# A change to a kernel

A Trainium2 kernel in raw Bass. Each change is traced through the code before it is run; then its result is given, and at the end why.

## The inputs

From the reference program:

~~~python
kernel_name = 'mk_metaformer_d1_conv_nhwc256_r4_9af472'
~~~

The reference program's inputs, by name, type and shape:

~~~text
x: float32 [2, 32, 32, 64]
L0_conv_W_prep: float32 [64, 1280]
L0_conv_b_prep: float32 [1280]
L0_conv_intrinsic: float32 [8, 15, 15, 65]
L0_conv_W_fin: float32 [256, 64]
L0_conv_b_fin: float32 [64]
L0_ffn_Wr: float32 [64, 8]
L0_ffn_br: float32 [8]
L0_ffn_ln_g: float32 [8, 64]
L0_ffn_ln_b: float32 [8, 64]
L0_ffn_W1: float32 [8, 64, 256]
L0_ffn_b1: float32 [8, 256]
L0_ffn_W2: float32 [8, 256, 64]
L0_ffn_b2: float32 [8, 64]
~~~

## The kernel

This version passes the check below. Parts that the changes do not touch are left out, as marked.

~~~python
from contextlib import ExitStack
import concourse.bass as bass
from concourse import mybir
F32 = mybir.dt.float32
F32R = mybir.dt.float32r
I32 = mybir.dt.int32
BF16 = mybir.dt.bfloat16
ALU = mybir.AluOpType
ACT = mybir.ActivationFunctionType
AX = mybir.AxisListType
P = 128
C = 64
NH, HD = 8, 32
WH = 8
WT = WH * WH
NW = 32
NPAIR = NW // 2
NG = NPAIR // 4
TOK = NW * WT
SIDE = 2 * WH - 1
NREL = SIDE * SIDE
# ... lines 22 to 28 stand in the diff
    for j in range(NG):
        plan += [(("xt", j), j, 1), (("xc", j), 4 + j, 1)]
    def prep(c, n):
        return [(("bd", c, n), 4 + n, 1 if c else 2)]
    for n in range(4):
        plan += prep(0, n)
    for s in range(NG):
        plan += [(("k", g, s), (2 * s + g) % 4, 1) for g in range(2)]
    for n in range(4):
# ... lines 38 to 44 stand in the diff
        plan += [(u, b, r) for u, b, r in pe_steps(step)]
    return plan
def pe_steps(t):
    s = []
    if t < NPAIR:
        if t == 0:
            s.append((("v", 0), 6, 1))
        s.append((("score", t), t % 2, 1))
        if t + 1 < NPAIR:
            s.append((("v", t + 1), 6, 1))
    if 1 <= t <= NPAIR:
        s.append((("o", t - 1), 2 + (t - 1) % 2, 1))
    if 2 <= t <= NPAIR + 1 and (t - 2) % 4 == 3:
# ... lines 58 to 90 stand in the diff
    return s
def metaformer_kernel(nc, x, W_prep, b_prep, rel, rel0, W_fin, b_fin, Wr, br, ln_g, ln_b, W1, b1,
                      W2, b2, out):
    before, at_fill, at_drain = {}, {}, {}
    fills, drains = [0] * 8, [0] * 8
    open_part = {}
    for use, bank, readers in make_plan():
        if readers == 0:
            if bank not in open_part:
                open_part[bank] = drains[bank]
            before[use] = (bank, open_part[bank])
            continue
        before[use] = (bank, open_part.pop(bank, drains[bank]))
        fills[bank] += 1
        drains[bank] += readers
        at_fill[use], at_drain[use] = (bank, fills[bank]), (bank, drains[bank])
    with ExitStack() as ctx:
        sem = lambda name: ctx.enter_context(nc.semaphore(name))
        bank_filled = [sem(f"bank{b}_filled") for b in range(8)]
        bank_drained = [sem(f"bank{b}_drained") for b in range(8)]
        PS = [ctx.enter_context(nc.psum_tensor(f"PS{b}", [P, 512], F32)) for b in range(8)]
        def filled(*use):
            return bank_filled[at_fill[use][0]], at_fill[use][1]
        def drained(*use):
            return bank_drained[at_drain[use][0]], at_drain[use][1]
# ... lines 116 to 118 left out
        def sb(name, shape, dt=F32, at=None):
            size = 2 if dt == BF16 else 4
            for n in shape[1:]:
                size *= n
            size = -(-size // 32) * 32
            where = at if at is not None else cursor
            t = nc.alloc_sbuf_tensor_at(name, shape, dt, offset=where[0])
            where[0] += size
            return t
        XR = sb("XR", [P, NPAIR, C])
        W2s = sb("W2s", [P, 16, C])
        KT = sb("KT", [P, 2, TOK])
        XC = sb("XC", [P, TOK], F32R)
        WVH = sb("WVH", [P, 256], F32R)
        WVL = sb("WVL", [P, 256], F32R)
# ... lines 134 to 156 stand in the diff
        tm_at = [cursor[0]]
        TM = sb("TM", [P, P, WT])
        bd_at = [[cursor[0]], [cursor[0] + 32768]]
# ... lines 160 to 165 stand in the diff
        W1E = sb("W1E", [C, NE * HID], at=tn_at)
        BFB = sb("BFB", [P, C], at=tn_at)
        RB = sb("RB", [NH, NREL], at=tn_at)
        EB = sb("EB", [NH, WH, SIDE, WH], at=tn_at)
# ... lines 170 to 172 left out
        XS = sb("XS", [P, NW, WT], F32R, at=r_at)
        ab_at = [r_at[0]]
        PM = sb("PM", [P, 2, WH, SIDE, WH], at=r_at)
        BI = sb("BI", [P, 4, WT], at=r_at)
        STG = [sb(f"STG{n}", [P, 2, 1024], at=r_at) for n in range(2)]
        late = [region]
        OR = sb("OR", [P, 8, 4, 2, HD + 1], at=late)
        ON = sb("ON", [P, 4, 2, 4, HD], at=late)
        ONT = sb("ONT", [P, 4, 2, P], at=late)
        VA = sb("VA", [P, 4, 4, 2], at=late)
        VB = sb("VB", [P, 4, 4, 2], at=late)
        RSC = sb("RSC", [P, 4, 4, 2], at=late)
        PX = sb("PX", [P, 4, NE], at=late)
        M1 = sb("M1", [P, 4], at=late)
        M2 = sb("M2", [P, 4], at=late)
        G3 = sb("G3", [P, 4, 3, NE], BF16, at=late)
# ... lines 189 to 191 left out
        BV = [sb(f"BV{n}", [P, NH, 2, HD + 1], at=ab_at) for n in range(3)]
        rest = [ab_at[0]]
        SSB = sb("SSB", [P, 512], at=rest)
        ZT = sb("ZT", [C, 512], at=rest)
        LG = sb("LG", [P, 4, NE], at=rest)
# ... lines 197 to 203 stand in the diff
        W1L = sb("W1L", [P, NE * HID], F32R, at=bd_at[0])
        X2 = sb("X2", [P, TOK], F32R, at=bd_at[0])
        W1R = sb("W1R", [P, 4, HID], at=bd_at[0])
        GT = sb("GT", [24, TOK], BF16, at=bd_at[0])
        HR = [sb(f"HR{n}", [P, 512], at=bd_at[1]) for n in range(4)]
        GB = [sb(f"GB{n}", [P, 512], at=bd_at[1]) for n in range(2)]
        AC = [sb(f"AC{n}", [P, 512], at=bd_at[1]) for n in range(2)]
        GM = sb("GM", [P, 512], at=bd_at[1])
        scratch = nc.dram_tensor("bias_rows", [NH, WH, SIDE * WH], F32).ap()
# ... lines 213 to 220 left out
        bias_out = sem("bias_out")
        bias_in = sem("bias_in")
# ... lines 223 to 228 left out
        bd_zeroed = sem("bd_zeroed")
        bv_zeroed = sem("bv_zeroed")
        pm_ready = sem("pm_ready")
        pn_ready = sem("pn_ready")
# ... lines 233 to 238 stand in the diff
        bd_in = [sem(f"bd_in{n}") for n in range(2)]
        xn_ready = sem("xn_ready")
        xhi_ready = sem("xhi_ready")
        sq_ready = sem("sq_ready")
        on_ready = sem("on_ready")
        z_ready = sem("z_ready")
        z2_ready = sem("z2_ready")
        x2hi_ready = sem("x2hi_ready")
        lg_ready = sem("lg_ready")
# ... lines 248 to 254 left out
        b1p_ready = sem("b1p_ready")
# ... lines 256 to 259 left out
        def _(sp):
            for j in range(NG):
                sp.dma_start(XR[:, 4 * j:4 * j + 4, :], x[:, 4 * j:4 * j + 4, :]).then_inc(x_in[j], 16)
            sp.dma_start(WS[0:C, :], W_prep).then_inc(wprep_in, 16)
            sp.dma_start(WS[C:P, :], W_prep).then_inc(wprep_in, 16)
            sp.dma_start(W1E[:, :].rearrange("p (e h) -> p e h", e=NE), W1).then_inc(w1e_in, 16)
            sp.dma_start(B1[:, :], b1).then_inc(b1_in, 16)
            sp.dma_start(REL[:, :, :, :], rel).then_inc(rel_in, 16)
            for dst, src in ((BP[:, :], b_prep),
                             (B2[:, :], b2), (LNG[0:C, :], ln_g), (LNG[C:P, :], ln_g),
                             (BFB[:, :], b_fin.partition_broadcast(P)),
                             (BRB[:, :], br.partition_broadcast(P)), (WRs[:, :], Wr),
                             (WF[:, :, :], W_fin), (W2s[:, :, :], W2)):
                sp.dma_start(dst, src).then_inc(small_in, 16)
            sp.wait_ge(bias_rows, 1)
# ... lines 275 to 284 stand in the diff
                    sp.wait_ge(*drained("bd", c, n))
                if c == 1:
                    sp.wait_ge(bd_zeroed, 2)
                else:
                    sp.wait_ge(*filled("t", 8 * (c - 2) + 7))
                for h in range(4):
                    r = slice(HD * h, HD * h + HD)
                    sp.dma_start(BD[c % 2][r, :, h, :], STG[c % 2][r, :, :]).then_inc(bd_in[c % 2], 16)
            sp.wait_ge(*filled("score", NPAIR // 2 - 1))
            for half in range(2):
                if half:
                    sp.wait_ge(w1l_ready, 4)
                for d in range(2):
                    sp.dma_start(W1R[d * C:d * C + C, :, :], W1[:, 4 * half:4 * half + 4, :]).then_inc(w1r_in, 16)
            for j in range(NG):
                sp.wait_ge(*drained("out", j))
                sp.dma_start(out[:, 4 * j:4 * j + 4, :], XR[:, 4 * j:4 * j + 4, :]).then_inc(result_out, 16)
# ... lines 302 to 304 left out
        def _(pool):
            n = [0]
            def step(ins):
                n[0] += 1
                ins.then_inc(pool_step, 1)
                pool.wait_ge(pool_step, n[0])
            pool.dma_start(LNB[:, :], ln_b).then_inc(lnb_in, 16)
            pool.dma_start(RB[:, :], rel0).then_inc(rel0_in, 16)
# ... lines 313 to 318 stand in the diff
            pool.wait_ge(consts_ready, 1)
            pool.tensor_tensor(CEN[:, :], CEN[:, :], IDN[:, :], ALU.add).then_inc(consts_ready, 1)
            pool.memset(BD[0][:, :, :, :], 0.0).then_inc(bd_zeroed, 1)
            pool.memset(BD[1][:, :, :, :], 0.0).then_inc(bd_zeroed, 1)
            pool.wait_ge(rel_in, 16)
            for ij in range(WH):
                src = REL[:, 1, :, :].rearrange("p g (r c) -> p g r c", c=SIDE)
                pool.tensor_copy(PM[:, :, ij, :, :], src[:, :, :, WH - 1 - ij:2 * WH - 1 - ij]).then_inc(pm_ready, 1)
# ... lines 327 to 335 left out
            for part in range(3):
                step(pool.affine_select(out=sel, in_=sel, compare_op=ALU.not_equal, fill=1.0, base=-NE * part,
                                        pattern=[[-2, 4], [-1, 2], [0, C]], channel_multiplier=1))
            step(pool.memset(TRI[:, :, :], 1.0))
            step(pool.affine_select(out=TRI[:, :, :], in_=TRI[:, :, :], compare_op=ALU.is_gt, fill=0.0, base=0,
                                    pattern=[[1, NE], [-1, NE]], channel_multiplier=0))
# ... lines 342 to 344 left out
            for m, v in enumerate(BV):
                if m == 2:
                    pool.wait_ge(*moved(5))
                step(pool.memset(v[:, :, :, :], 0.0))
# ... lines 349 to 354 stand in the diff
                bank, count = before[use]
                if count:
                    pe.wait_ge(bank_drained[bank], count)
                return PS[bank]
            def end(ins, *use):
                ins.then_inc(bank_filled[at_fill[use][0]], 1)
# ... lines 361 to 363 left out
            for e in range(NE):
                for c in range(2):
                    m = nc.tensor.matmul(ps[:, 2 * e + c:2 * e + c + 1], W1E[:, e * HID + c * P:e * HID + c * P + P],
                                         LNB[:, e:e + 1], start=True, stop=True)
# ... lines 368 to 390 left out
            def prep(c, n):
                g, s = divmod(n, 2)
                half = c % 2
# ... lines 394 to 428 left out
            for c in range(4):
                if c == 2:
                    pe.wait_ge(pm_ready, WH)
# ... lines 432 to 439 left out
            def score(t):
# ... lines 441 to 451 left out
                for g in range(2):
                    for w in range(2):
                        lo = (2 * t + w) * WT
                        lq = lo % 1024
                        dst = ps[w * C:w * C + C, :].rearrange("p (h g o) -> p h g o", h=4, g=2)[:, :, g, :]
# ... lines 457 to 459 left out
            def weighted(t):
                pe.wait_ge(*drained("score", t))
                pe.wait_ge(*drained("v", t))
                ps = begin("o", t)
                for h in range(4):
                    for g in range(2):
                        dst = ps[g * C:g * C + C, h * 66:h * 66 + 66]
# ... lines 467 to 470 left out
            def squares(t):
                q = t % 4
                pe.wait_ge(sq_ready, t + 1)
                last = q == 3
                ps = begin("ss", t // 4) if last else begin("ss part", t)
                m = nc.tensor.matmul(ps[32 * q:32 * q + 32, :], ONES2[:, :], SQ[t % 2][:, :], start=True, stop=True)
                m.then_inc(bank_filled[4] if last else sq_used, 1)
# ... lines 478 to 496 left out
            for t in range(LAG + 4 * NG + 2):
                for use, _, _ in pe_steps(t):
                    kind, a = use[0], use[1]
                    if kind == "v":
                        if a == 0:
                            pe.wait_ge(wvh_ready, 1)
                            pe.wait_ge(wvl_ready, 1)
# ... lines 504 to 523 left out
                    elif kind == "on":
                        half = use[2]
                        pe.wait_ge(on_ready, 4 * a + 2 * half + 2)
# ... lines 527 to 533 left out
                    elif kind == "y":
                        if a == 0:
                            pe.wait_ge(small_in, 16 * N_SMALL)
                        pe.wait_ge(*drained("on", a, 1))
# ... lines 538 to 543 left out
                    elif kind == "zt":
                        pe.wait_ge(z_ready, a + 1)
# ... lines 546 to 549 left out
                    elif kind == "lg":
                        pe.wait_ge(*drained("zt", a))
# ... lines 552 to 556 left out
                    elif kind == "x2":
                        pe.wait_ge(z2_ready, a + 1)
# ... lines 559 to 571 left out
                    elif kind == "gb":
                        if a % 4 == 0:
                            pe.wait_ge(*drained("gt", a // 4))
# ... lines 575 to 577 left out
                    elif kind == "h":
                        if a == 0:
                            pe.wait_ge(w1h_ready, NE)
                            pe.wait_ge(w1l_ready, NE)
                        if a % 16 == 0:
                            pe.wait_ge(*drained("x2", a // 16))
# ... lines 584 to 597 left out
        def spread_first(engine, add, heads):
            engine.wait_ge(bd_zeroed, 1)
            for n in range(4):
                g, s = divmod(n, 2)
                engine.wait_ge(*filled("bd", 0, n))
                for h in heads:
                    r = slice(HD * h, HD * h + HD)
                    dst = token_order(0, BD[0][r, g, h, :])[:, 16 * s:16 * s + 16, :]
                    last = add(dst, PS[4 + n][r, :].rearrange("p (w o) -> p w o", w=16),
                               BP[r, 2 * KINDS[0] + g:2 * KINDS[0] + g + 1])
                last.then_inc(bank_drained[4 + n], 1)
        def stage(engine, add, c, n):
            g, s = divmod(n, 2)
            if c >= 3:
                engine.wait_ge(*moved(c - 2))
            engine.wait_ge(*filled("bd", c, n))
            bias = BP[:, 2 * KINDS[c] + g:2 * KINDS[c] + g + 1]
            if KINDS[c] == Q:
                last = add(STG[c % 2][:, g, 512 * s:512 * s + 512], PS[4 + n][:, :], bias)
            else:
# ... lines 618 to 623 stand in the diff
            def act_spread(dst, src, bias):
                return A(dst, src, ACT.Identity, bias=bias)
            act.wait_ge(wprep_in, 32)
            A(WHI[:, :], WS[:, 0:V * 256], ACT.Copy).then_inc(whi_ready, 1)
            for j in range(NG):
                act.wait_ge(*filled("xt", j))
                A(XS[:, 8 * j:8 * j + 8, :].rearrange("p w o -> p (w o)"), PS[j][:, :],
                  ACT.Copy).then_inc(xhi_ready, 1)
                act.wait_ge(*filled("xc", j))
                A(XC[:, 512 * j:512 * j + 512], PS[4 + j][:, :], ACT.Copy).then_inc(xchi_ready, 1)
            act.wait_ge(small_in, 16 * N_SMALL)
            spread_first(act, act_spread, range(2))
            for s in range(NG):
                for g in range(2):
                    act.wait_ge(*filled("k", g, s))
                    b = (2 * s + g) % 4
                    A(KT[:, g, 512 * s:512 * s + 512], PS[b][:, :], ACT.Identity,
                      bias=BP[:, 2 * K_ + g:2 * K_ + g + 1]).then_inc(bank_drained[b], 1)
            for n in range(0, 4, 2):
                stage(act, act_spread, 1, n)
# ... lines 644 to 656 stand in the diff
                ep = u % 4
                c, d = divmod(r, 2)
                col = 2 * (2 * ep + d) + c
                act.wait_ge(*filled("h", n))
                if n >= 4:
                    u0, c0 = divmod(n // 2 - 2, 2)
                    if c0:
                        act.wait_ge(*filled("e", u0))
                    else:
                        act.wait_ge(down_done, u0 + 1)
                b = n % 3
                A(HR[n % 4][:, :], PS[b][:, :], ACT.Gelu, bias=B1P[:, col:col + 1]).then_inc(bank_drained[b], 1)
            for t in range(LAG + 4 * NG):
                if t < NPAIR:
                    for tv in ([0, 1] if t == 0 else [t + 1]):
# ... lines 672 to 678 left out
                        for w in range(2):
                            last = A(BV[tv % 3][w * C:w * C + C, :, w, 0:HD],
                                     PS[6][w * C:w * C + C, 0:256].rearrange("p (h d) -> p h d", h=NH), ACT.Copy)
                        last.then_inc(bank_drained[6], 1)
                        if t == 0 and tv == 0:
                            continue
                    act.wait_ge(*drained("score", t))
                    if t >= 2 and (t - 2) % 4 == 3:
                        act.wait_ge(*filled("ss", (t - 2) // 4))
                    elif t >= 2:
                        act.wait_ge(sq_used, t - 1 - (t - 1) // 4)
                    A(SQ[t % 2][:, :], SR[t % 3][:, :], ACT.Square).then_inc(sq_ready, 1)
                if 1 <= t <= NPAIR:
                    a = t - 1
# ... lines 693 to 699 stand in the diff
                if 5 <= t and (t - 5) % 4 == 0 and (t - 5) // 4 < NG:
                    j = (t - 5) // 4
                    if j >= 1:
                        act.wait_ge(*filled("st", j - 1))
                    else:
# ... lines 705 to 757 stand in the diff
            def step(ins):
                n[0] += 1
                ins.then_inc(dve_step, 1)
                dve.wait_ge(dve_step, n[0])
            V_ = nc.vector
            def inverse_root(y, v, work):
                step(V_.tensor_scalar(y.bitcast(I32), v.bitcast(I32), -0.5, float(0x5F3759DF), ALU.mult, ALU.add))
                for _ in range(3):
                    step(V_.scalar_tensor_tensor(out=work, in0=y, scalar=-0.5, in1=y, op0=ALU.mult, op1=ALU.mult))
                    step(V_.tensor_tensor(work, work, v, ALU.mult))
                    step(V_.scalar_tensor_tensor(out=y, in0=work, scalar=1.5, in1=y, op0=ALU.add, op1=ALU.mult))
            def moments(xin, j):
                for q in range(4):
                    last = V_.bn_stats(BNS[:, q, :], xin[:, q, :])
# ... lines 772 to 803 stand in the diff
            V_.tensor_tensor(B1P[:, :], PS[7][:, 0:16], B1[:, :], ALU.add).then_inc(bank_drained[7], 1)
            for j in range(NG):
                dve.wait_ge(xhi_ready, j + 1)
                lo = XS[C:P, 8 * j:8 * j + 8, :].rearrange("p w o -> p (w o)")
                V_.tensor_tensor(lo, PS[j][C:P, :], lo.bitcast(F32), ALU.subtract).then_inc(bank_drained[j], 1)
            for j in range(NG):
                dve.wait_ge(xchi_ready, j + 1)
                lo = XC[C:P, 512 * j:512 * j + 512]
                V_.tensor_tensor(lo, PS[4 + j][C:P, :], lo.bitcast(F32), ALU.subtract).then_inc(bank_drained[4 + j], 1)
            dve.wait_ge(rel_in, 16)
            for oj in range(WH):
                src = REL[:, 0, :, ::-1].rearrange("p g (y c) -> p g y c", c=SIDE)
                last = V_.tensor_copy(PN[:, :, oj, :, :], src[:, :, :, WH - 1 - oj:2 * WH - 1 - oj])
            last.then_inc(pn_ready, 1)
            dve.wait_ge(small_in, 16 * N_SMALL)
            V_.tensor_tensor(XR[:, :, :], XR[:, :, :], BFB[:, :].unsqueeze(1).to_broadcast([P, NPAIR, C]),
                             ALU.add).then_inc(b1p_ready, 1)
            def dve_spread(dst, src, bias):
                return V_.tensor_scalar(dst, src, bias, None, ALU.add)
            spread_first(dve, dve_spread, range(2, 4))
            for nn in range(1, 4, 2):
# ... lines 825 to 847 stand in the diff
                u = t - LAG - 2
                if 0 <= u < 4 * NG:
                    j, ep = divmod(u, 4)
                    if ep == 0 and j >= 2:
                        dve.wait_ge(*filled("out", j - 2))
                    dve.wait_ge(*drained("gb", u))
# ... lines 854 to 857 left out
                    dst = AC[j % 2] if ep == 0 else GM
                    ins = V_.scalar_tensor_tensor(out=dst[:, :], in0=PS[b][:, :], scalar=B2[:, ep:ep + 1],
                                                  in1=GB[u % 2][:, :], op0=ALU.add, op1=ALU.mult)
                    ins.then_inc(bank_drained[b], 1)
                    if ep:
                        dve.wait_ge(*drained("e", u))
                        V_.tensor_tensor(AC[j % 2][:, :], AC[j % 2][:, :], GM[:, :], ALU.add).then_inc(gate_done, 1)
                j, r = divmod(t - LAG - 6, 4)
                if r == 0 and 0 <= j < NG:
                    y = XR[:, 4 * j:4 * j + 4, :]
                    dve.wait_ge(*filled("out", j))
                    V_.tensor_tensor(y, PS[6][:, 0:256].rearrange("p (q c) -> p q c", q=4), y,
                                     ALU.add).then_inc(bank_drained[6], 1)
                if t < NPAIR:
# ... lines 872 to 875 left out
                        dve.wait_ge(*filled("o", t - 3))
                        dve.wait_ge(sq_ready, t - 2)
                    dve.wait_ge(*filled("score", t))
# ... lines 879 to 886 stand in the diff
                                            in1=W1H[:, cols].bitcast(F32), op0=ALU.mult,
                                            op1=ALU.subtract).then_inc(w1l_ready, 1)
                j, r = divmod(t - 6, 4)
# ... lines 890 to 966 stand in the diff
                    step(V_.tensor_tensor(PR[:, :, :], PR[:, :, :], M2[:, :].unsqueeze(2).to_broadcast([P, 4, NE]),
                                          ALU.mult))
                    if j >= 1:
                        dve.wait_ge(*filled("gt", j - 1))
                    step(V_.tensor_copy(G3[:, :, 0, :], PR[:, :, :]))
                    step(V_.tensor_tensor(PR[:, :, :], PR[:, :, :], G3[:, :, 0, :], ALU.subtract))
                    step(V_.tensor_copy(G3[:, :, 1, :], PR[:, :, :]))
                    V_.tensor_tensor(G3[:, :, 2, :], PR[:, :, :], G3[:, :, 1, :], ALU.subtract).then_inc(g3_ready, 1)
def kernel(**inputs):
# ... lines 976 to 979 left out
    rel = a["L0_conv_intrinsic"].reshape(2, 4, NREL, 1 + 2 * HD)
# ... lines 981 to 1006 left out
~~~

## The check

Each version is built for the chip and then run in the instruction-level simulator with its race detector on. The run must end, and the outputs must be finite and agree with the reference within bounds. A version can fail by a data race, a semaphore race, a deadlock, NaN or inf, wrong values, a read of memory that it has not written, or a refusal by the build. The simulator fills memory that was never written with NaN and refuses most reads of bytes that still belong to an earlier tile.

## Change 1, to the kernel above

~~~diff
--- before.py
+++ after.py
@@ -22,7 +22,7 @@
 NE, HID = 8, 256
 EPS_C, EPS_T, EPS_S = 1e-6, 1e-5, 1e-5
 QN, Q, K_, KM, V = range(5)
-LAG = 16
+LAG = 17
 KINDS = [QN, QN, KM, KM, Q, Q]
 def make_plan():
     plan = [(("b1",), 7, 1)]
@@ -38,7 +38,7 @@
         plan += prep(1, n)
     for c in range(4):
         for i in range(8):
-            plan += [(("t", 8 * c + i), i % 4, 1)]
+            plan += [(("t", 8 * c + i), i % 4, 2 if c < 2 else 1)]
             if i % 2 == 0:
                 plan += prep(c + 2, i // 2)
     for step in range(LAG + NG * 4 + 2):
@@ -58,33 +58,24 @@
         s.append((("ss", (t - 2) // 4), 4, 1))
     elif 2 <= t <= NPAIR + 1:
         s.append((("ss part", t - 2), 4, 0))
-    j, r = divmod(t - 6, 4)
-    if r == 0 and 0 <= j < NG:
-        s.append((("st", j), 5, 1))
-    j, r = divmod(t - 8, 4)
-    if r == 0 and 0 <= j < NG:
-        s += [(("on", j, 0), 5, 1), (("on", j, 1), 7, 1)]
-    j, r = divmod(t - 9, 4)
-    if r == 0 and 0 <= j < NG:
-        s.append((("y", j), 5, 1))
-    j, r = divmod(t - 11, 4)
-    if r == 0 and 0 <= j < NG:
-        s.append((("zt", j), 7, 1))
-    j, r = divmod(t - 12, 4)
-    if r == 0 and 0 <= j < NG:
-        s += [(("lg", j), 6, 1), (("x2", j), 7, 1)]
-    j, r = divmod(t - 13, 4)
-    if r == 0 and 0 <= j < NG:
-        s.append((("gt", j), 7, 1))
+    for kind, lag, uses in (
+            ("st", 6, [(("st",), 5, 1)]),
+            ("zt", 14, [(("zt",), 6, 1)]),
+            ("on", 10, [(("on", 0), 7, 1), (("on", 1), 5, 1)]),
+            ("y", 11, [(("y",), 7, 1)]),
+            ("x2", 15, [(("x2",), 5, 1), (("lg",), 6, 1)]),
+            ("gt", 16, [(("gt",), 6, 1)])):
+        j, r = divmod(t - lag, 4)
+        if r == 0 and 0 <= j < NG:
+            s += [((use[0], j) + use[1:], bank, readers) for use, bank, readers in uses]
     u = t - LAG
     if 0 <= u < 4 * NG:
-        s.append((("gb", u), 5, 1))
         s += [(("h", 4 * u), (4 * u) % 3, 1), (("h", 4 * u + 1), (4 * u + 1) % 3, 1)]
     if 1 <= u <= 4 * NG:
         s.append((("e", u - 1), 3 + (u - 1) % 2, 1))
     if 0 <= u < 4 * NG:
         s += [(("h", 4 * u + 2), (4 * u + 2) % 3, 1), (("h", 4 * u + 3), (4 * u + 3) % 3, 1)]
-        s.append((("e part", u), 3 + u % 2, 0))
+        s += [(("gb", u), 5, 1), (("e part", u), 3 + u % 2, 0)]
     j, r = divmod(t - LAG - 5, 4)
     if r == 0 and 0 <= j < NG:
         s.append((("out", j), 6, 1))
@@ -134,23 +125,23 @@
         WF = sb("WF", [P, 2, C])
         IDN = sb("IDN", [P, P])
         IDB = sb("IDB", [P, P], BF16)
-        CEN = sb("CEN", [P, P])
         II = sb("II", [P, C])
         ONES2 = sb("ONES2", [P, 32])
         SEL = sb("SEL", [24, 4, P], BF16)
-        TRI = sb("TRI", [P, NE, NE])
+        TRI = sb("TRI", [P, NE, NE], BF16)
         BP = sb("BP", [P, 10])
         B1 = sb("B1", [P, 16])
         B1P = sb("B1P", [P, 16])
         B2 = sb("B2", [P, 4])
         LNG = sb("LNG", [P, NE])
-        LNB = sb("LNB", [C, NE])
         BRB = sb("BRB", [P, NE])
         WRs = sb("WRs", [C, NE])
         MV = sb("MV", [P, NPAIR, 2])
         RS = sb("RS", [P, NPAIR])
         VE = sb("VE", [P, NPAIR])
-        RA = sb("RA", [P, 32])
+        RZ = sb("RZ", [P, 3, NG, 4])
+        NHALF = sb("NHALF", [P, 32])
+        RA = sb("RA", [P, 8])
         BNS = sb("BNS", [P, 4, 6])
         tn_at = [cursor[0]]
         TN = sb("TN", [P, NPAIR, 4, 2, WT])
@@ -160,6 +151,8 @@
         BD = [sb(f"BD{n}", [P, 2, 4, 1024]) for n in range(2)]
         region = cursor[0]
         XN = sb("XN", [P, NPAIR, 2, C], at=tm_at)
+        CEN = sb("CEN", [P, P], at=tm_at)
+        LNB = sb("LNB", [C, NE], at=tm_at)
         WS = sb("WS", [P, 1280], at=tm_at)
         REL = sb("REL", [P, 2, 2, NREL], at=tm_at)
         PN = sb("PN", [P, 2, WH, SIDE, WH], at=tm_at)
@@ -197,7 +190,7 @@
         PR = sb("PR", [P, 4, NE], at=rest)
         Z = sb("Z", [P, 4, C], at=rest)
         Z2 = sb("Z2", [P, 4, 2, C], at=rest)
-        CG = sb("CG", [P, 4, NE, NE], BF16, at=rest)
+        CG = sb("CG", [P, 4, NE, NE], at=rest)
         CE = sb("CE", [P, 4, NE, NE], BF16, at=rest)
         assert rest[0] <= 229344, rest
         W1H = sb("W1H", [P, NE * HID], F32R, at=bd_at[0])
@@ -233,6 +226,10 @@
         bias_rows = sem("bias_rows_ready")
         whi_ready = sem("whi_ready")
         wlo_ready = sem("wlo_ready")
+        var_ready = sem("var_ready")
+        mv_ready = sem("mv_ready")
+        rsc_ready = sem("rsc_ready")
+        rz_ready = sem("rz_ready")
         wvh_ready = sem("wvh_ready")
         wvl_ready = sem("wvl_ready")
         xchi_ready = sem("xchi_ready")
@@ -275,10 +272,10 @@
             sp.dma_start(scratch, EB[:, :, :, :].rearrange("h j r c -> h j (r c)")).then_inc(bias_out, 16)
             sp.wait_ge(bias_out, 16)
             for g in range(2):
-                for ii in range(WH):
-                    lo = (WH - 1 - ii) * WH
-                    src = scratch[4 * g:4 * g + 4, :, lo:lo + WT].rearrange("h j o -> j h o")
-                    r0 = g * C + ii * WH
+                for oy in range(WH):
+                    lo = (WH - 1 - oy) * WH
+                    src = scratch[4 * g:4 * g + 4, :, lo:lo + WT].rearrange("h j i -> j h i")
+                    r0 = g * C + oy * WH
                     sp.dma_start(BI[r0:r0 + WH, :, :], src).then_inc(bias_in, 16)
             for c in range(1, 6):
                 for n in range(4):
@@ -313,6 +310,7 @@
             step(pool.memset(IDN[:, :], 0.0))
             pool.affine_select(out=IDN[:, :], in_=IDN[:, :], compare_op=ALU.not_equal, fill=1.0, base=0,
                                pattern=[[-1, P]], channel_multiplier=1).then_inc(consts_ready, 1)
+            step(pool.memset(NHALF[:, :], -0.5))
             step(pool.memset(CEN[:, :], 0.0))
             step(pool.memset(CEN[0:C, 0:C], -1.0 / WT))
             step(pool.memset(CEN[C:P, C:P], -1.0 / WT))
@@ -349,6 +347,32 @@
                 step(pool.memset(v[0:C, :, 0, HD:HD + 1], 1.0))
                 pool.memset(v[C:P, :, 1, HD:HD + 1], 1.0).then_inc(bv_zeroed, 1)
                 pool.wait_ge(bv_zeroed, m + 1)
+            G = nc.gpsimd
+            for t in range(NPAIR + 12):
+                j, r = divmod(t - 6, 4)
+                if r == 0 and 0 <= j < NG:
+                    pool.wait_ge(var_ready, j + 1)
+                    vb = VB[:, :, :, :].rearrange("p q h g -> p (q h g)")
+                    step(G.tensor_scalar(vb, vb, 0.0, 1.0 / (WT - 1), ALU.max, ALU.mult))
+                    step(G.tensor_scalar(vb, vb, EPS_S, None, ALU.add))
+                    if j >= 1:
+                        pool.wait_ge(on_ready, 4 * j)
+                    G.tensor_tensor(RSC[:, :, :, :].rearrange("p q h g -> p (q h g)"), vb, NHALF[:, :],
+                                    ALU.pow).then_inc(rsc_ready, 1)
+                j, r = divmod(t - 12, 4)
+                if r == 0 and 0 <= j < NG:
+                    pool.wait_ge(mv_ready, j + 1)
+                    pool.wait_ge(rsc_ready, min(j + 2, NG))
+                    v, r1, r2 = MV[:, 4 * j:4 * j + 4, 1], RZ[:, 0, j, :], RZ[:, 1, j, :]
+                    work = RZ[:, 2, j, :]
+                    step(G.tensor_scalar(work, v, EPS_T, None, ALU.add))
+                    G.tensor_tensor(r1, work, NHALF[:, 0:4], ALU.pow).then_inc(rz_ready, 1)
+                    pool.wait_ge(rz_ready, 2 * j + 1)
+                    step(G.tensor_tensor(work, r1, r1, ALU.mult))
+                    step(G.tensor_tensor(work, work, v, ALU.mult))
+                    step(G.tensor_scalar(work, work, EPS_T, None, ALU.add))
+                    G.tensor_tensor(r2, work, NHALF[:, 0:4], ALU.pow).then_inc(rz_ready, 1)
+                    pool.wait_ge(rz_ready, 2 * j + 2)
         @block.tensor
         def _(pe):
             def begin(*use):
@@ -618,6 +642,16 @@
                 last = add(token_order(c, STG[c % 2][:, g, :])[:, 16 * s:16 * s + 16, :],
                            PS[4 + n][:, :].rearrange("p (w o) -> p w o", w=16), bias)
             last.then_inc(bank_drained[4 + n], 1)
+        def move_tn(engine, copy, tile, w):
+            o0 = 4 * tile
+            if tile == 0:
+                engine.wait_ge(b1p_ready, 1)
+                engine.wait_ge(bias_out, 16)
+            engine.wait_ge(*filled("t", tile))
+            for g in range(2):
+                src = PS[tile % 4][g * C:g * C + C, :].rearrange("p (o h t w) -> p w o h t", o=4, h=4, w=2)[:, w]
+                last = copy(TN[w * C:w * C + C, :, :, g, o0:o0 + 4].rearrange("p t h o -> p o h t"), src)
+            last.then_inc(bank_drained[tile % 4], 1)
         @block.scalar
         def _(act):
             A = nc.scalar.activation
@@ -644,13 +678,9 @@
             A(WVH[:, :], WS[:, V * 256:], ACT.Copy).then_inc(wvh_ready, 1)
             for tile in range(32):
                 c, i = divmod(tile, 8)
-                if c >= 2:
-                    act.wait_ge(*filled("t", tile))
-                    i0 = 4 * (tile - 16)
-                    A(TM[:, :, i0:i0 + 4].rearrange("p w i -> p i w"),
-                      PS[tile % 4][:, :].rearrange("p (i w) -> p i w", i=4), ACT.Copy)\
-                        .then_inc(bank_drained[tile % 4], 1)
-                elif i % 2 == 0:
+                if c < 2:
+                    move_tn(act, lambda dst, src: A(dst, src, ACT.Copy), tile, 0)
+                if i % 2 == 0:
                     stage(act, act_spread, c + 2, i // 2)
             def hidden_act(n):
                 u, r = divmod(n, 4)
@@ -693,7 +723,7 @@
                     if a == 0:
                         act.wait_ge(*filled("bd", 5, 3))
                     if a >= 8:
-                        act.wait_ge(on_ready, 4 * (a // 4 - 1) )
+                        act.wait_ge(on_ready, a - 7)
                     act.wait_ge(*filled("o", a))
                     A(OR[:, a % 8, :, :, :].rearrange("p h w d -> p (h w d)"), PS[2 + a % 2][:, 0:264],
                       ACT.Copy).then_inc(bank_drained[2 + a % 2], 1)
@@ -705,53 +735,50 @@
                         act.wait_ge(*moved(5))
                     act.wait_ge(*filled("ss", j))
                     A(SSB[:, :], PS[4][:, :], ACT.Copy).then_inc(bank_drained[4], 1)
-                j, r = divmod(t - 8, 4)
+                j, r = divmod(t - 10, 4)
                 if r == 0 and 0 <= j < NG:
                     for half in range(2):
                         act.wait_ge(*filled("on", j, half))
                         if half == 0 and j >= 1:
                             act.wait_ge(*filled("y", j - 1))
                         for q in range(2):
-                            src = PS[5 + 2 * half][:, 2 * q * P:2 * q * P + 2 * P].rearrange("p (w g o) -> p g w o", w=2, g=2)
+                            src = PS[7 - 2 * half][:, 2 * q * P:2 * q * P + 2 * P].rearrange("p (w g o) -> p g w o", w=2, g=2)
                             last = A(ONT[:, 2 * half + q, :, :].rearrange("p g (w o) -> p g w o", w=2), src, ACT.Copy)
-                        last.then_inc(bank_drained[5 + 2 * half], 1)
+                        last.then_inc(bank_drained[7 - 2 * half], 1)
                 if 8 <= t < 16:
                     e = t - 8
                     if e % 4 == 0:
                         act.wait_ge(w1r_in, 32 * (e // 4 + 1))
                     A(W1H[:, e * HID:e * HID + HID], W1R[:, e % 4, :], ACT.Copy,
                       scale=LNG[:, e:e + 1]).then_inc(w1h_ready, 1)
-                j, r = divmod(t - 11, 4)
+                j, r = divmod(t - 14, 4)
                 if r == 0 and 0 <= j < NG:
                     if j >= 1:
                         act.wait_ge(*filled("lg", j - 1))
                     act.wait_ge(*filled("zt", j))
-                    A(ZT[:, :], PS[7][0:C, :], ACT.Copy).then_inc(bank_drained[7], 1)
-                j, r = divmod(t - 12, 4)
+                    A(ZT[:, :], PS[6][0:C, :], ACT.Copy).then_inc(bank_drained[6], 1)
+                j, r = divmod(t - 15, 4)
                 if r == 0 and 0 <= j < NG:
                     act.wait_ge(*filled("x2", j))
-                    A(X2[:, 512 * j:512 * j + 512], PS[7][:, :], ACT.Copy).then_inc(x2hi_ready, 1)
+                    A(X2[:, 512 * j:512 * j + 512], PS[5][:, :], ACT.Copy).then_inc(x2hi_ready, 1)
                     act.wait_ge(lg_ready, j + 1)
                     A(PX[:, :, :], LG[:, :, :], ACT.Exp).then_inc(px_ready, 1)
-                j, r = divmod(t - 13, 4)
+                j, r = divmod(t - 16, 4)
                 if r == 0 and 0 <= j < NG:
                     act.wait_ge(*filled("gt", j))
-                    A(GT[:, 512 * j:512 * j + 512], PS[7][0:24, 0:256].bitcast(BF16),
-                      ACT.Copy).then_inc(bank_drained[7], 1)
+                    A(GT[:, 512 * j:512 * j + 512], PS[6][0:24, 0:256].bitcast(BF16),
+                      ACT.Copy).then_inc(bank_drained[6], 1)
                 u = t - LAG
                 if 0 <= u < 4 * NG:
+                    if u == 0:
+                        act.wait_ge(*filled("score", NPAIR - 1))
+                        act.wait_ge(b1p_ready, 1)
+                    for n in range(4 * u, 4 * u + 4):
+                        hidden_act(n)
                     if u >= 2:
                         act.wait_ge(*drained("e", u - 2))
-                    if u == 0:
-                        act.wait_ge(*filled("score", NPAIR - 1))
                     act.wait_ge(*filled("gb", u))
                     A(GB[u % 2][:, :], PS[5][:, :], ACT.Copy).then_inc(bank_drained[5], 1)
-                    if u == 0:
-                        act.wait_ge(b1p_ready, 1)
-                    hidden_act(4 * u)
-                    hidden_act(4 * u + 1)
-                    hidden_act(4 * u + 2)
-                    hidden_act(4 * u + 3)
         @block.vector
         def _(dve):
             n = [0]
@@ -772,32 +799,32 @@
                 step(last)
                 for q in range(4):
                     last = V_.bn_aggr(MV[:, 4 * j + q, :], BNS[:, q, :])
-                step(last)
+                return last
             def deviation(j0, j1, eps):
                 cols = slice(4 * j0, 4 * j1)
                 step(V_.tensor_scalar(VE[:, cols], MV[:, cols, 1], eps, None, ALU.add))
                 inverse_root(RS[:, cols], VE[:, cols], RA[:, 0:4 * (j1 - j0)])
-            def normalise(dst, xin, j):
+            def normalise(dst, xin, root, j):
                 for q in range(4):
-                    t = 4 * j + q
-                    last = V_.tensor_scalar(dst(q), xin(q), MV[:, t, 0:1], RS[:, t:t + 1], ALU.subtract, ALU.mult)
+                    last = V_.tensor_scalar(dst(q), xin(q), MV[:, 4 * j + q, 0:1], root(q), ALU.subtract, ALU.mult)
                 return last
             def twice(x):
                 return x.unsqueeze(1).to_broadcast([P, 2, C])
             for half in range(2):
                 for j in (2 * half, 2 * half + 1):
                     dve.wait_ge(x_in[j], 16)
-                    moments(XR[:, 4 * j:4 * j + 4, :], j)
+                    step(moments(XR[:, 4 * j:4 * j + 4, :], j))
                 deviation(2 * half, 2 * half + 2, EPS_C)
                 for j in (2 * half, 2 * half + 1):
-                    normalise(lambda q: XN[:, 4 * j + q, :, :], lambda q: twice(XR[:, 4 * j + q, :]), j)\
+                    normalise(lambda q: XN[:, 4 * j + q, :, :], lambda q: twice(XR[:, 4 * j + q, :]),
+                              lambda q: RS[:, 4 * j + q:4 * j + q + 1], j)\
                         .then_inc(xn_ready, 1)
             dve.wait_ge(whi_ready, 1)
             V_.tensor_tensor(WLO[:, :], WS[:, 0:V * 256], WHI[:, :].bitcast(F32), ALU.subtract).then_inc(wlo_ready, 1)
             dve.wait_ge(rel0_in, 16)
-            for ij in range(WH):
-                src = RB[:, :].rearrange("p (r c) -> p r c", c=SIDE)
-                last = V_.tensor_copy(EB[:, ij, :, :], src[:, :, WH - 1 - ij:2 * WH - 1 - ij])
+            for oj in range(WH):
+                src = RB[:, ::-1].rearrange("p (y c) -> p y c", c=SIDE)
+                last = V_.tensor_copy(EB[:, oj, :, :], src[:, :, WH - 1 - oj:2 * WH - 1 - oj])
             last.then_inc(bias_rows, 1)
             dve.wait_ge(b1_in, 16)
             dve.wait_ge(*filled("b1"))
@@ -825,23 +852,23 @@
                 stage(dve, dve_spread, 1, nn)
             dve.wait_ge(wvh_ready, 1)
             V_.tensor_tensor(WVL[:, :], WS[:, V * 256:], WVH[:, :].bitcast(F32), ALU.subtract).then_inc(wvl_ready, 1)
-            dve.wait_ge(bias_in, 16 * 16)
             for c in range(4):
                 for i in range(8):
                     tile = 8 * c + i
                     if c < 2:
-                        o0 = 4 * tile
+                        move_tn(dve, V_.tensor_copy, tile, 1)
+                    else:
+                        i0 = 4 * (tile - 16)
+                        if tile == 16:
+                            dve.wait_ge(bias_in, 16 * 16)
+                            dve.wait_ge(*filled("t", 15))
+                            dve.wait_ge(wvl_ready, 1)
                         dve.wait_ge(*filled("t", tile))
-                        for g in range(2):
-                            r = slice(g * C, g * C + C)
-                            for w in range(2):
-                                src = PS[tile % 4][r, :].rearrange("p (o h t w) -> p w o h t", o=4, h=4, w=2)[:, w]
-                                bias = BI[r, :, o0:o0 + 4].rearrange("p h o -> p o h").unsqueeze(3)
-                                dst = TN[w * C:w * C + C, :, :, g, o0:o0 + 4].rearrange("p t h o -> p o h t")
-                                last = V_.tensor_tensor(dst, src, bias.to_broadcast([C, 4, 4, NPAIR]), ALU.add)
-                        last.then_inc(bank_drained[tile % 4], 1)
-                    elif i % 2 == 0:
-                        stage(dve, dve_spread, c + 2, i // 2)
+                        bias = BI[:, :, i0:i0 + 4].rearrange("p h i -> p i h").unsqueeze(3)
+                        V_.tensor_tensor(TM[:, :, i0:i0 + 4].rearrange("p (h w) i -> p i h w", h=4),
+                                         PS[tile % 4][:, :].rearrange("p (i h w) -> p i h w", i=4, h=4),
+                                         bias.to_broadcast([P, 4, 4, NW]), ALU.add)\
+                            .then_inc(bank_drained[tile % 4], 1)
             dve.wait_ge(b1p_ready, 1)
             dve.wait_ge(*drained("t", 15))
             for t in range(LAG + 4 * NG + 3):
@@ -879,8 +906,8 @@
                     dst = SR[t % 3][:, :]
                     V_.tensor_tensor(dst, PS[t % 2][:, :], TN[:, t, :, :, :].rearrange("p h g o -> p (h g o)"),
                                      ALU.add).then_inc(bank_drained[t % 2], 1)
-                if 8 <= t < 16:
-                    e = t - 8
+                if 9 <= t < 17:
+                    e = t - 9
                     dve.wait_ge(w1h_ready, e + 1)
                     cols = slice(e * HID, e * HID + HID)
                     V_.scalar_tensor_tensor(out=W1L[:, cols], in0=W1R[:, e % 4, :], scalar=LNG[:, e:e + 1],
@@ -890,77 +917,76 @@
                 if r == 0 and 0 <= j < NG:
                     q0 = (4 * j) % 8
                     dve.wait_ge(*drained("o", 4 * j + 3))
+                    sums = OR[:, q0:q0 + 4, :, :, HD].rearrange("p q h w -> p q (h w)")
+                    step(V_.scalar_tensor_tensor(out=VA[:, :, :, :].rearrange("p q h w -> p q (h w)"), in0=sums,
+                                                 scalar=-1.0 / WT, in1=sums, op0=ALU.mult, op1=ALU.mult))
+                    if j >= 1:
+                        dve.wait_ge(rsc_ready, j)
                     dve.wait_ge(*filled("st", j))
-                    sums = OR[:, q0:q0 + 4, :, :, HD]
-                    step(V_.tensor_tensor(VA[:, :, :, :], sums, sums, ALU.mult))
                     ss = PS[5][:, :].rearrange("p (h q r) -> p q h r", h=4, q=4)[:, :, :, 0:2]
-                    step(V_.tensor_scalar(VA[:, :, :, :], VA[:, :, :, :], -1.0 / WT, None, ALU.mult))
                     V_.tensor_tensor(VB[:, :, :, :], ss, VA[:, :, :, :], ALU.add).then_inc(bank_drained[5], 1)
                     dve.wait_ge(*drained("st", j))
-                    step(V_.tensor_scalar(VB[:, :, :, :], VB[:, :, :, :], 0.0, 1.0 / (WT - 1), ALU.max, ALU.mult))
-                    step(V_.tensor_scalar(VB[:, :, :, :], VB[:, :, :, :], EPS_S, None, ALU.add))
-                    inverse_root(RSC[:, :, :, :].rearrange("p q h g -> p (q h g)"),
-                                 VB[:, :, :, :].rearrange("p q h g -> p (q h g)"), RA[:, :])
-                j, r = divmod(t - 7, 4)
+                    V_.tensor_copy(VA[:, 0, 0, 0:1], VB[:, 0, 0, 0:1]).then_inc(var_ready, 1)
+                j, r = divmod(t - 9, 4)
                 if r == 0 and 0 <= j < NG:
                     q0 = (4 * j) % 8
+                    dve.wait_ge(rsc_ready, j + 1)
                     if j >= 1:
+                        dve.wait_ge(*filled("on", j - 1, 0))
                         dve.wait_ge(*filled("on", j - 1, 1))
                     for q in range(4):
                         V_.tensor_tensor(ON[:, q, :, :, :].rearrange("p w h d -> p h w d"),
                                          OR[:, q0 + q, :, :, 0:HD],
                                          RSC[:, q, :, :].unsqueeze(3).to_broadcast([P, 4, 2, HD]),
                                          ALU.mult).then_inc(on_ready, 1)
-                j, r = divmod(t - 9, 4)
+                j, r = divmod(t - 12, 4)
                 if r == 0 and 0 <= j < NG:
                     x1 = XR[:, 4 * j:4 * j + 4, :]
                     dve.wait_ge(*filled("y", j))
-                    V_.tensor_tensor(x1, PS[5][:, 0:256].rearrange("p (q c) -> p q c", q=4), x1,
-                                     ALU.add).then_inc(bank_drained[5], 1)
+                    V_.tensor_tensor(x1, PS[7][:, 0:256].rearrange("p (q c) -> p q c", q=4), x1,
+                                     ALU.add).then_inc(bank_drained[7], 1)
                     dve.wait_ge(*drained("y", j))
-                    moments(x1, j)
-                    deviation(j, j + 1, EPS_T)
-                j, r = divmod(t - 10, 4)
+                    moments(x1, j).then_inc(mv_ready, 1)
+                j, r = divmod(t - 13, 4)
                 if r == 0 and 0 <= j < NG:
                     if j >= 1:
                         dve.wait_ge(*filled("zt", j - 1))
-                    normalise(lambda q: Z[:, q, :], lambda q: XR[:, 4 * j + q, :], j).then_inc(z_ready, 1)
+                        dve.wait_ge(*filled("x2", j - 1))
+                    dve.wait_ge(rz_ready, 2 * j + 1)
+                    normalise(lambda q: Z[:, q, :], lambda q: XR[:, 4 * j + q, :], lambda q: RZ[:, 0, j, q:q + 1],
+                              j).then_inc(z_ready, 1)
                     dve.wait_ge(z_ready, j + 1)
-                    moments(Z[:, :, :], j)
-                j, r = divmod(t - 11, 4)
-                if r == 0 and 0 <= j < NG:
-                    deviation(j, j + 1, EPS_T)
-                    if j >= 1:
-                        dve.wait_ge(*filled("x2", j - 1))
-                    normalise(lambda q: Z2[:, q, :, :], lambda q: twice(Z[:, q, :]), j).then_inc(z2_ready, 1)
-                j, r = divmod(t - 12, 4)
-                if r == 0 and 0 <= j < NG:
+                    dve.wait_ge(rz_ready, 2 * j + 2)
+                    V_.tensor_tensor(Z2[:, :, :, :], Z[:, :, :].unsqueeze(2).to_broadcast([P, 4, 2, C]),
+                                     RZ[:, 1, j, :].unsqueeze(2).unsqueeze(3).to_broadcast([P, 4, 2, C]),
+                                     ALU.mult).then_inc(z2_ready, 1)
+                j, r = divmod(t - 15, 4)
+                if r == 0 and 0 <= j < NG:
+                    dve.wait_ge(x2hi_ready, j + 1)
+                    lo = X2[C:P, 512 * j:512 * j + 512]
+                    V_.tensor_tensor(lo, PS[5][C:P, :], lo.bitcast(F32), ALU.subtract).then_inc(bank_drained[5], 1)
                     dve.wait_ge(*filled("lg", j))
-                    last = V_.tensor_tensor(LG[:, :, :], PS[6][:, 0:32].rearrange("p (q e) -> p q e", q=4),
-                                            BRB[:, :].unsqueeze(1).to_broadcast([P, 4, NE]), ALU.add)
-                    last.then_inc(bank_drained[6], 1)
+                    V_.tensor_tensor(LG[:, :, :], PS[6][:, 0:32].rearrange("p (q e) -> p q e", q=4),
+                                     BRB[:, :].unsqueeze(1).to_broadcast([P, 4, NE]), ALU.add)\
+                        .then_inc(bank_drained[6], 1)
                     dve.wait_ge(*drained("lg", j))
                     step(V_.tensor_reduce(M1[:, :], LG[:, :, :], AX.X, ALU.max))
                     V_.tensor_tensor(LG[:, :, :], LG[:, :, :], M1[:, :].unsqueeze(2).to_broadcast([P, 4, NE]),
                                      ALU.subtract).then_inc(lg_ready, 1)
-                    dve.wait_ge(x2hi_ready, j + 1)
-                    lo = X2[C:P, 512 * j:512 * j + 512]
-                    V_.tensor_tensor(lo, PS[7][C:P, :], lo.bitcast(F32), ALU.subtract).then_inc(bank_drained[7], 1)
+                    dve.wait_ge(lg_ready, j + 1)
+                    other = LG[:, :, :].unsqueeze(2).to_broadcast([P, 4, NE, NE])
+                    own = LG[:, :, :].unsqueeze(3).to_broadcast([P, 4, NE, NE])
+                    flat = lambda m: m[:, :, :, :].rearrange("p q e f -> p q (e f)")
+                    step(V_.tensor_tensor(CG[:, :, :, :], other, own, ALU.subtract))
+                    step(V_.scalar_tensor_tensor(out=flat(CE), in0=flat(CG), scalar=0.0,
+                                                 in1=TRI[:, :, :].rearrange("p e f -> p (e f)").unsqueeze(1)
+                                                 .to_broadcast([P, 4, NE * NE]),
+                                                 op0=ALU.is_equal, op1=ALU.mult))
+                    step(V_.scalar_tensor_tensor(out=flat(CG), in0=flat(CG), scalar=0.0, in1=flat(CE),
+                                                 op0=ALU.is_gt, op1=ALU.add))
+                    step(V_.tensor_reduce(PR[:, :, :], CG[:, :, :, :], AX.X, ALU.add))
                     dve.wait_ge(px_ready, j + 1)
-                    step(V_.tensor_reduce(M1[:, :], PX[:, :, :], AX.X, ALU.add))
-                    step(V_.reciprocal(M2[:, :], M1[:, :]))
-                    step(V_.tensor_tensor(PR[:, :, :], PX[:, :, :], M2[:, :].unsqueeze(2).to_broadcast([P, 4, NE]),
-                                          ALU.mult))
-                    other = PR[:, :, :].unsqueeze(2).to_broadcast([P, 4, NE, NE])
-                    own = PR[:, :, :].unsqueeze(3).to_broadcast([P, 4, NE, NE])
-                    for q in range(4):
-                        step(V_.tensor_tensor(CG[:, q], other[:, q], own[:, q], ALU.is_gt))
-                        step(V_.tensor_tensor(CE[:, q], other[:, q], own[:, q], ALU.is_equal))
-                    step(V_.tensor_tensor(CE[:, :, :, :], CE[:, :, :, :],
-                                          TRI[:, :, :].unsqueeze(1).to_broadcast([P, 4, NE, NE]), ALU.mult))
-                    step(V_.tensor_tensor(CG[:, :, :, :], CG[:, :, :, :], CE[:, :, :, :], ALU.add))
-                    step(V_.tensor_reduce(LG[:, :, :], CG[:, :, :, :], AX.X, ALU.add))
-                    step(V_.scalar_tensor_tensor(out=PR[:, :, :], in0=LG[:, :, :], scalar=1.5, in1=PR[:, :, :],
+                    step(V_.scalar_tensor_tensor(out=PR[:, :, :], in0=PR[:, :, :], scalar=1.5, in1=PX[:, :, :],
                                                  op0=ALU.is_lt, op1=ALU.mult))
                     step(V_.tensor_reduce(M1[:, :], PR[:, :, :], AX.X, ALU.add))
                     step(V_.reciprocal(M2[:, :], M1[:, :]))
~~~

### Trace

1. Hunks in order.
- `LAG` 16 to 17; `t` tiles with c < 2 get two readers.
- `pe_steps`: lags and banks of zt, on, y, x2, gt change, as does the lag of lg, and gb moves behind the h uses.
- Buffers: CEN and LNB move to `tm_at`, TRI becomes BF16, RZ and NHALF are new, RA shrinks, CG becomes F32.
- Four semaphores: `var_ready`, `mv_ready`, `rsc_ready`, `rz_ready`.
- BI is laid out by o rows; EB is built from reversed RB.
- Pool gets NHALF and a loop of `pow` roots.
- `move_tn` splits a tile between ACT (w=0) and DVE (w=1); ACT takes the stages, DVE the TM copies plus bias.
- ACT and DVE main loops follow the new lags and banks; ranking uses logits.

2. Space. The main cursor loses CEN 512, LNB 32, TRI 128 and RA 96, and gains RZ 192 and NHALF 128: net -448. `rest` gains 512 for CG. From BV on, `rest` runs BV 6336 + SSB 2048 + ZT 2048 + LG 128 + PR 128 + Z 1024 + Z2 2048 + CG 1024 + CE 512 = 15296. STG ends at 7680 + 1024 + 16384 = 25088 from PM's start, a buffer that already fitted and has moved down by 448; the end of `rest` moves up by 512 - 448 = 64. The `tm_at` aliases total 8192+512+32+5120+3600+7680 = 25136, below TM's 32768.

3. Do TM writes destroy CEN, LNB, XN, WS, REL or PN too early? TM is first written at tile 16, by DVE, after `filled("t", 15)`, `wvl_ready` and `filled("t", 16)`. LNB is read by the b1 matmuls and XN by the xt/xc ones, all earlier on PE; the Trainium skill's TensorE page says matmuls complete in program order. WS: ACT's last read precedes `wvh_ready`, and DVE's own read is behind `wvl_ready`. REL's Pool reads precede `pm_ready`, on which PE waits at c == 2 before filling tile 16. The matmul naming CEN is left out; its printed producer (identity minus 1/64) fits the early xc use.

4. Do TN writes destroy W1E, BFB, RB or EB? `move_tn` at tile 0 waits `b1p_ready` (BFB read), `bias_out` (EB read, hence RB read before `bias_rows`) and `filled("t", 0)` (W1E read by PE). Both ACT and DVE run these waits, so the removed early `bias_in` wait is replaced.

5. Tile counts. Tile 0 on bank 0 has two drains, one from each engine; tile 4 must wait for both, tile 15 likewise on bank 3. DVE's later `drained("t", 15)` covers ACT's half of TN, and tile 19 cannot drain early because PE waits before filling it. Do the two engines collide? ACT reads `PS[tile % 4][g * C:g * C + C, :]` for w=0 and DVE the same partitions for w=1, both after only `filled("t", tile)`. Both start at g=0, and nothing orders them. The Trainium skill's PSUM page counts ScalarE read against VectorE read on one bank and quadrant as a collision on silicon. These are two reads with disjoint destinations, so no value depends on their order in memory terms; whether the simulator's detector reports a read pair is not shown by the code. This stays open as the leading risk.

6. Bias. Reversed RB gives rb[14-y, 14-c]. Row lo = (7-oy)*8 and offset 7-oj make y = 7-oy+iy, c = 7-oj+ix, so the value is rb[7+oy-iy, 7+oj-ix]. The old form gave rb[7-iy+oy, 7-ix+ox], which is equal. BI is [g·64+o, h, i], and TM gets `p i h w` with 4×4×32 = 512 columns, matching one bank. DVE waits `bias_in` 256 before tile 16. SQ[0] overlaps BI, but ACT first writes it at t=0 after `drained("score", 0)`, an increment DVE makes after tile 31.

7. Pool order: roots at t = 6, 10, 14, 18, and RZ at 12, 16, 20, 24. At t=12 it wants `rsc_ready` min(2, 4) = 2, already given at 6 and 10; at 24 it wants 4, given at 18. The loop bound 28 covers it. At t=10 it waits `on_ready` 4, from DVE t=9, which needs only `rsc_ready` 1. No cycle. VB is rewritten by DVE only after `rsc_ready` j, and RSC by Pool only after `on_ready` 4j. VA's rewrite at t=10 follows the t=9 wait on `rsc_ready`, which implies the t=6 copy finished. Pool touches SBUF only: VB, RSC, MV, RZ, NHALF. NHALF is written under `step` before use, and vb is [P, 32] like it. Whether Pool accepts `ALU.pow` is something the Trainium skill does not say.

8. Banks: ACT's `PS[7 - 2 * half]` gives 7 then 5, as planned; y 7, zt 6, x2 5, lg 6, gt 6 and gb 5 all match.
- t=14: PE does v15, st2, zt0, on1. zt0 needs `z_ready` 1 (DVE t=13) and v15 drained at ACT's start of t=14; on1 half 1 needs st2 drained by DVE t=14. ACT reaches on, then zt.
- t=15: x2_0 needs on1 half 1 drained (ACT t=14). ACT copies X2, then waits `lg_ready`; DVE waits `x2hi_ready` first, then lg, then increments. No cycle.
- t=17: h0 needs `w1l_ready` 8, from DVE t=16; gb0 comes after gt0 (t=16).
- t=22: zt2 then out0 on bank 6; DVE drains out0 at t=23 ahead of lg2. The last out is PE t=34 < 35 and DVE t=35 < 36.

9. `act.wait_ge(on_ready, a - 7)`: a=8 waits 1, the q=0 read of OR slot 0; a=11 waits 4. The increments come in order from DVE. ACT t=9 waits on DVE t=9, which needs o 6 and the roots only. Closed.

10. Arithmetic. r1 = (v+eps)^-0.5; the second variance is v·r1² with zero mean, so Z2 = Z·r2 is right. Ranking by logits with TRI for ties gives the same top two, and softmax's denominator cancels in the later normalisation. The flattened STT merges (e f), contiguous in CG, CE and TRI; `sums` merges h step 66 with w step 33. RA [P, 8] suits the two-tile `deviation`. PX and LG are reused only after `px_ready` and `lg_ready`. Nothing wrong is found.

11. Forecast. Orders, counts and values close. The riskiest new access is the simultaneous ACT and DVE read of one `t` bank. As a read pair its data are protected on both sides by `filled("t", tile)` and the two-drain count that PE waits for. If the checker counts read-read bank conflicts, that is a first failure of kind B; a refusal of Pool `pow` is the second risk. A pass is more likely.

Verdict before the run: it passes the check (chance of passing: 68 in 100).

### Result

The version failed with a data race.

~~~text
PsumBankConflict: PSUM bank conflict (core 0): DVE READ(PS0) and the earlier Activation READ(PS0) both use PSUM bank 0, partitions 0-31, and nothing orders them: the earlier instruction is Activation instruction #29 and engine DVE is only synchronized with Activation instructions through #28.
Prior Instruction I-1958 : ACT Activation wait:S[bank0_filled]>=4 out=[dt.float32@TN_76_set:[[8192, 64], [1, 4], [128, 4], [512, 16]]] in=[dt.float32@PS0_set:[[512, 64], [2, 256]], 0, 1, 0] func=ActivationFunctionType.Copy 
Current Instruction I-2689 : DVE TensorCopy wait:S[bank0_filled]>=4 out=[dt.float32@TN_76_set+524288:[[8192, 64], [1, 4], [128, 4], [512, 16]]] in=[dt.float32@PS0_set+1:[[512, 64], [2, 256]]] 
~~~

## Trying a fix

Step 5 named this read pair: Activation #29 (w=0) and DVE (`PS0_set+1`, w=1) both read bank 0, partitions 0-31, after `bank0_filled` 4; DVE knows Activation through #28 only. The engines need disjoint quadrants, so `move_tn` must split by g, as `spread_first` splits by heads.

~~~diff
--- before.py
+++ after.py
@@ -643,5 +643,5 @@
                            PS[4 + n][:, :].rearrange("p (w o) -> p w o", w=16), bias)
             last.then_inc(bank_drained[4 + n], 1)
-        def move_tn(engine, copy, tile, w):
+        def move_tn(engine, copy, tile, g):
             o0 = 4 * tile
             if tile == 0:
@@ -649,5 +649,5 @@
                 engine.wait_ge(bias_out, 16)
             engine.wait_ge(*filled("t", tile))
-            for g in range(2):
+            for w in range(2):
                 src = PS[tile % 4][g * C:g * C + C, :].rearrange("p (o h t w) -> p w o h t", o=4, h=4, w=2)[:, w]
                 last = copy(TN[w * C:w * C + C, :, :, g, o0:o0 + 4].rearrange("p t h o -> p o h t"), src)
~~~

Activation now reads partitions 0-63 and DVE 64-127, so the two reads share no quadrant. The four (g, w) copies still write every part of TN once, and each engine still gives one drain per tile, so the two-reader count holds. No space changes. The remaining risk is a second fault behind this one, such as the Pool `pow` or the aliased CEN, whose reader is left out. A pass is more likely. Chance of passing: 77 in 100.

The patched version passed the check.

The pass confirms the split by partition halves, the two-drain count and Pool's `ALU.pow` under this check; the patched version was not run on a chip. The patch cures the fault: two reads released by the same fill now fall in different quadrants, so no added order is needed. The try's "must split by g" is stricter than the rule: a wait that orders the two reads would also have met it. The split of each tile between ACT and DVE stays, by g instead of by w. The printed code shows no other place to mend.

## Why change 1 failed

Deciding rule, from the message and the PSUM page that step 5 cites: two engines may not use one bank and 32-partition quadrant at once, two reads included, while different quadrants of a bank may be read together. Before the change DVE alone read the c < 2 tiles and ACT alone the c >= 2 tiles. On a chip, overlapping reads raise `PSUM_COLLISION` and mostly return wrong data, as the page measured.

The trace in hindsight. Step 5 found the exact pair, cited the collision rule and kept it as the leading risk, but played it down: "no value depends on their order in memory terms". That treats PSUM as plain memory. Colliding readers mostly get wrong data, so disjoint destinations protect nothing. Step 11 repeats the error with "its data are protected on both sides": the fill wait and the two-drain count order PE against the readers, never ACT against DVE, so its "Orders, counts and values close" was false too.

Step 2 counts REL as 3600 bytes, but `sb` rounds to 32, giving 3616 and a total of 25152, still below 32768. Step 7's "which needs only `rsc_ready` 1" and step 9's "needs o 6 and the roots only" understate DVE's waits at t=9: it waits for `filled("score", 9)`, `sq_ready` 7 and `w1h_ready` 1 too. ACT gives the last two at t=6 and t=8, and the passing run shows that no cycle follows.

The second risk named, `ALU.pow` on Pool, is untouched by the repair and present in the patched version, so it was no fault for this check.

To carry over. When work on one PSUM tile is split between two engines, reads included, check that the split is by 32-partition quadrant or by bank, or that a wait orders the two. Interleaved columns and disjoint destinations do not separate two reads of one bank and quadrant.
